# A change to a kernel

A Trainium2 kernel in raw Bass. Each change is traced through the code before it is run; then its result is given, and at the end why.

## The kernel

This version passes the check below. Parts that the changes do not touch are left out, as marked.

~~~python
from contextlib import ExitStack
import concourse.bass as bass
from concourse import mybir
F32 = mybir.dt.float32
F32R = mybir.dt.float32r
BF16 = mybir.dt.bfloat16
I32 = mybir.dt.int32
U8 = mybir.dt.uint8
ALU = mybir.AluOpType
ACT = mybir.ActivationFunctionType
AX_X = mybir.AxisListType.X
P = 128
# ... lines 13 to 15 left out
def each(engine, first, end, body):
    if end - first == 1:
        body(first)
    elif end > first:
        with engine.Fori(first, end) as i:
            body(i)
# ... lines 22 to 29 left out
def gated_cross_attention_and_moe(
    nc, x, ctx, mask, g_xattn, g_ffn, Wq, bq, Wk, bk, Wv, bv, Wo, bo,
    gate_w, W1, b1, W2, b2, sW1, sb1, sW2, sb2, out,
):
    B, SQ, D = x.shape
    SK = ctx.shape[1]
    H = 16
    DH = D // H
    E, _, F = W1.shape
    NT = B * SQ // P
    TB = SQ // P
    C = D // P
    FC = F // P
    HC = H // C
    CTX = B * SK
    SCALE = float(DH) ** -0.5
    HK = H * SK
    CHUNKS, NPAIR = [], 0
    for j in range(0, HK, P):
        h0, h1 = j // SK, (min(j + P, HK) - 1) // SK + 1
        CHUNKS.append((h0, h1, NPAIR, min(P, HK - j)))
        NPAIR += h1 - h0
    NCH = len(CHUNKS)
    PARTS = ((0, 4), (4, 8), (8, NCH))
    FIRST = 3
    PAIRS = H // 2
# ... lines 56 to 62 stand in the diff
    NB = NT - NA
    NR = (TOP * NT * P + E * (P - 1)) // P
    TILES = NA + NR + NB
    R0, R1 = NA, NA + NR
    PH = E + 2
# ... lines 68 to 75 stand in the diff
    rows_v = rows.rearrange("(t p) d -> t p d", p=P)
    y_v = routed_y.rearrange("(t p) d -> t p d", p=P)
    chunked = lambda w: w.rearrange("(c p) n -> p c n", p=P)
    W1_v = W1.rearrange("e (c p) f -> e p c f", p=P)
    W2_v = W2.rearrange("e (c p) h -> e p c h", p=P)
    with ExitStack() as stack:
        def sb(name, shape, dt=F32, where=stack):
            return where.enter_context(nc.sbuf_tensor(name, shape, dt))
        def sem(name):
            return stack.enter_context(nc.semaphore(name))
# ... lines 86 to 93 left out
        stage2 = sb("stage2", [P, FC, D])
        ident = sb("ident", [P, P])
        ones = sb("ones", [P, P], BF16)
        before = sb("before", [P, P], BF16)
# ... lines 98 to 128 left out
        kstack = a("kstack", [P, GROUPED, C, CTX], F32R)
        kd = a("kd", [P, 2, GROUPED, C, 2, SK], F32R)
        kT = kd[:].rearrange("p n g c h k -> p (n g c h k)").rearrange("p (s c n) -> p s c n", s=2, c=C)
        qstack = a("qstack", [P, 2, GROUPED, C, P], F32R)
        vals = x2[0:SK].rearrange("k t d -> k (t d)")[:, NT * D - B * H * (DH + 1):].rearrange(
            "k (h b d) -> k h b d", b=B, d=DH + 1)
        spread_v = a("spread_v", [P, NPAIR, B, DH + 1])
        early = stage1[:].rearrange("p c f -> p (c f)")
# ... lines 137 to 145 stand in the diff
        rstd = a("rstd", [P, NT])
        nw = a("nw", [P, 3, NT])
        xn = a("xn", [P, 2, D])
# ... lines 149 to 151 left out
        prob = front[:, 0:H * SK].rearrange("p (h k) -> p h k", k=SK)
        probT = a("probT", [P, NCH, P])
# ... lines 154 to 189 left out
        half = sb("half", [P, 2, NT])
        ps = stack.enter_context(nc.psum_tensor("ps", [P, 8, 512], F32))
        HG = (6, 6, 4)
        p_s12 = ps[:, 0:2, 0:HG[0] * SK].rearrange("p n (h k) -> p n h k", k=SK)
        p_s3 = ps[:, 2, 0:HG[2] * SK].rearrange("p (h k) -> p h k", k=SK)
        H12 = HG[0] + HG[1]
        BANK_PAIRS = HG[0] // 2
        part_bank = (3, 4, 3)
        p_in = ps[:, 5, 0:D]
# ... lines 199 to 205 stand in the diff
        p_x = ps[:, 5, 0:D].rearrange("p (c q) -> p c q", q=P)
        p_place = ps[:, 7, 0:(NT + 1) * E].rearrange("p (t e) -> p t e", e=E)
# ... lines 208 to 214 stand in the diff
            stage1_in stage2_in b1_in b2_in w1h_in w2h_in split_w1 split_w2 w1_ready w2_ready
            xT_ps xT_hi xT_lo h_ps h_add h_act hT_ps hT_hi hT_lo y_ps y_mid y_sum y_done y_stored
            g_mid out_ready out_stored""".split()
        S = {n: sem(n) for n in names}
# ... lines 219 to 222 left out
        def qrow(t, part, c):
            return qT[:, bass.ds(t % 2, 1), part, c, :].rearrange("p o q -> p (o q)")
        def stacked(row, g):
# ... lines 226 to 231 stand in the diff
        def _(sp):
            sp.dma_start(ctx_r[:, 0:NCT - 1, :],
                         ctx_v[0:(NCT - 1) * P, :].rearrange("(t p) d -> p t d", p=P)).then_inc(S["ctx_in"], 16)
# ... lines 235 to 237 left out
            sp.dma_start(xres[:, 0:FIRST, :], x_v[:, 0:FIRST, :]).then_inc(S["x_in0"], 16)
# ... lines 239 to 243 left out
            def load_rows(i, parity, kind):
                if not isinstance(i, int) or i >= 2:
                    sp.wait_ge(S["xT_ps"], i - 1)
                if kind == "routed":
                    src = rows_v[bass.ds(i - R0, 1)].rearrange("o p d -> (o p) d")
                else:
                    src = x2[:, bass.ds(i if kind == "early" else i - NR, 1), :].rearrange("p o d -> p (o d)")
                sp.dma_start(xrow[:, parity, :], src).then_inc(xrow_in[parity], 16)
            def move_keys():
                sp.wait_ge(S["k_zero"], 1)
                sp.wait_ge(S["kT_sb"], 2 * C)
                for g in range(GROUPED):
                    sp.dma_start(stacked(0, g), keys_of(0, g)).then_inc(S["k_stacked"], 16)
                sp.wait_ge(S["kT_lo"], 2 * C)
                for g in range(GROUPED // 2):
                    sp.dma_start(stacked(1, g), keys_of(1, g)).then_inc(S["k_stacked"], 16)
            def move_queries(t, parity):
                sp.wait_ge(S["q_sb"], t + 1)
                met(sp)
                there = q_moved_to[bass.ds(t, 1)].rearrange("o p s c q -> (o p) s c q")
                sp.dma_start(there, qT[:, parity]).then_inc(S["q_moved"], 16)
                if not isinstance(t, int) or t >= 2:
                    sp.wait_ge(S["s_ps"], t - 1)
                sp.wait_ge(S["q_moved"], 16 * t + 16)
                for row, part in enumerate((0, 0, 1)):
                    sp.dma_start(qstack[row * ROWS:(row + 1) * ROWS, parity, :, :, :].bitcast(F32),
                                 there[:, part].rearrange("(g r) c q -> r g c q", r=ROWS)
# ... lines 271 to 276 left out
            sp.wait_ge(S["ones_set"], 1)
# ... lines 278 to 285 left out
            SHARE = -(-NR // NB)
            for n in range(NB):
# ... lines 288 to 290 left out
                part = rows_v[n * SHARE:min((n + 1) * SHARE, NR)]
                sp.dma_start(part.rearrange("t p d -> p t d"), zeros[:].unsqueeze(1).to_broadcast(
                    [P, part.shape[0], D])).then_inc(S["rows_zeroed"], 16)
# ... lines 294 to 303 left out
            each(sp, 0, NT // 2 - 1, store_pair)
# ... lines 305 to 311 left out
        def _(pool):
            def load_w1(p, src):
                pool.dma_start(stage1[:], src).then_inc(S["stage1_in"], 16)
            def load_w2(p, src):
                pool.dma_start(stage2[:], src).then_inc(S["stage2_in"], 16)
            sW1_v, sW2_v = chunked(sW1), chunked(sW2)
            pool.memset(ident[:], 0.0).then_inc(S["consts"], 1)
            pool.memset(ones[:], 1.0).then_inc(S["consts"], 1)
# ... lines 320 to 326 stand in the diff
            pool.affine_select(out=ident[:], in_=ident[:], compare_op=ALU.not_equal, fill=1.0, base=0,
                               pattern=[[-1, P]], channel_multiplier=1).then_inc(S["consts"], 1)
            pool.affine_select(out=before[:], in_=before[:], compare_op=ALU.is_gt, fill=0.0, base=0,
# ... lines 330 to 350 stand in the diff
            pool.dma_start(kstack[ONE:ONE + 1, :, :], mask.rearrange("b k -> (b k)").unsqueeze(0).unsqueeze(0).to_broadcast(
                [1, PAIRS, CTX])).then_inc(S["mask_in"], 16)
# ... lines 353 to 359 stand in the diff
                some = slice(half * (GROUPED // 2), (half + 1) * (GROUPED // 2))
                one = [P, PAIRS // 2, 2, SK]
                pool.tensor_tensor(
                    kd[:, b % 2, some, :, :, :].rearrange("p g c h k -> p (g c) h k"),
                    kstack[:, some, :, b * SK:(b + 1) * SK].bitcast(F32).rearrange("p g c k -> p (g c) k"
                                                                                 ).unsqueeze(2).to_broadcast(one),
                    headsel[:].unsqueeze(1).unsqueeze(3).to_broadcast(one), ALU.mult
                ).then_inc(S["kd_ready"], 1)
            def normal(t):
                pool.wait_ge(S["ln_newton"], 4 * (1 + (t >= FIRST) + (t >= NT // 2)))
                pool.wait_ge(S["xn_ready"], t)
                pool.wait_ge(S["xnT_ps"], t - 1)
                pool.tensor_scalar(xn[:, t % 2, :], xres[:, t, :], mv[:, t, 0:1], rstd[:, t:t + 1],
                                   ALU.subtract, ALU.mult).then_inc(S["xn_ready"], 1)
            def add_bo(t0, t1):
                pool.wait_ge(S["bo_scaled"], 1)
                pool.wait_ge(S["xn_ready"], t1)
                pool.tensor_tensor(xres[:, t0:t1, :], xres[:, t0:t1, :],
                                   bo_bc[:].unsqueeze(1).to_broadcast([P, t1 - t0, D]), ALU.add
                                   ).then_inc(S["bo_added"], t1 - t0)
            def normal_two(t):
# ... lines 381 to 384 left out
                pool.tensor_scalar(x2row[:], xres[:, t, :], mv2[:, 0:1], nw2[:, 3:4], ALU.subtract, ALU.mult
# ... lines 386 to 400 left out
            def load_quarter_2(s, src, q):
                pool.dma_start(quarter_2(stage2, q), quarter_2(src, q)).then_inc(S["stage2_in"], 16)
# ... lines 403 to 408 left out
            def split_quarter_2(p, q):
                pool.wait_ge(S["stage2_in"], 64 * p + 64)
                pool.wait_ge(S["w2h_in"], 64 * p + 64)
                pool.tensor_tensor(quarter_2(w2hl[:, p, :, D:2 * D], q), quarter_2(stage2, q),
# ... lines 413 to 422 left out
            def split_w2(p, s):
# ... lines 424 to 426 left out
                pool.tensor_tensor(both[:, :, D:2 * D], stage2[:], both[:, :, 0:D].bitcast(F32),
# ... lines 428 to 440 left out
                pool.sem_inc(S["w2_ready"], 1)
            shared_b = (sb1.partition_broadcast(P), sb2.partition_broadcast(P))
            expert_b = lambda e: (b1[bass.ds(e, 1), :].rearrange("o f -> (o f)").partition_broadcast(P),
# ... lines 444 to 496 stand in the diff
                    normal_two(t - 2)
                if 5 <= t + 4 < NT:
                    normal(t + 4)
                if 2 <= t // 2 + 2 < B:
                    key_diag(t // 2 + 2, t % 2)
                if 5 <= t + 4 < NT:
                    add_bo(t + 4, t + 5)
# ... lines 504 to 509 stand in the diff
                    load_quarter_2(0, sW2_v, t - 5)
                    split_quarter_1(0, t - 5)
                if t == 9:
                    pool.wait_ge(S["split_w1"], 4)
                    ready_1(0)
                    load_b1(1, expert_b(0)[0])
                    load_b2(1, expert_b(0)[1])
                if 9 <= t < 13:
                    load_quarter_1(1, first_w1, t - 9)
                    split_quarter_2(0, t - 9)
                if t == 13:
                    pool.wait_ge(S["split_w2"], 4)
                    ready_2(0)
                if 13 <= t < 15:
                    load_quarter_2(1, first_w2, t - 13)
            for t in range(NT + 2):
                step(t)
# ... lines 527 to 539 left out
            pool.iota(tile_i[:], pattern=[[1, TILES], [0, PH - 1]], base=0, channel_multiplier=0).then_inc(S["tiles_set"], 1)
# ... lines 541 to 580 left out
        def _(pe):
            mm = nc.tensor.matmul
            pe.wait_ge(S["consts"], 9)
            pe.wait_ge(S["zero_set"], 1)
            pe.wait_ge(S["ctx_in"], 32)
            for k in range(NCT):
                n = min(P, CTX - k * P)
                dst = ps[:, k, :]
# ... lines 589 to 594 left out
            for n in range(2):
                pe.wait_ge(S["ctxT_sb"], (-(-HALF // P), NCT)[n])
                for co in range(C):
                    for ci in range(C):
                        last = mm(ps[:, k_banks[C * n + co], 0:HALF], wk[:, ci, co * P:(co + 1) * P],
# ... lines 600 to 605 stand in the diff
                        last = mm(dst[:, (b % 2) * D:(b % 2 + 1) * D], ctxT[:, ci, b * SK:(b + 1) * SK], wv[:, ci, :],
# ... lines 607 to 612 stand in the diff
                                               ident[0:E, 0:E])
                last.then_inc(S["gT_ps"], 1)
            def turn_rows(i, parity):
# ... lines 616 to 625 left out
            def up(i, p, s):
                pe.wait_ge(S["w1_ready"], p + 1)
                pe.wait_ge(S["xT_lo"], i + 1)
                for n in range(2):
                    if not isinstance(i, int) or i >= 1:
                        pe.wait_ge(S["h_add"], 2 * i - 1 + n)
                    part = lambda w, c: w[:, bass.ds(s, 1), c, n * (F // 2):(n + 1) * (F // 2)].rearrange(
                        "p o f -> p (o f)")
                    for c in range(C):
                        mm(p_h[:, n, :], xTh[:, c, :], part(w1l, c), start=c == 0, stop=False)
                        mm(p_h[:, n, :], xTh[:, c, :], part(w1h, c), start=False, stop=False)
                        last = mm(p_h[:, n, :], xTl[:, c, :], part(w1h, c), start=False, stop=c == C - 1)
                    last.then_inc(S["h_ps"], 1)
            def down(i, p, s):
                pe.wait_ge(S["w2_ready"], p + 1)
                if not isinstance(i, int) or i >= 1:
                    pe.wait_ge(S["y_sum"], i)
                for c in range(FC):
                    if c % (FC // 2) == 0:
                        pe.wait_ge(S["hT_lo"], 2 * i + 1 + c // (FC // 2))
                    part = lambda n: w2hl[:, bass.ds(s, 1), c, 0:n].rearrange("p o f -> p (o f)")
                    mm(p_y, hTh[:, c, :], part(2 * D), start=c == 0, stop=False)
                    last = mm(p_y[:, 0:D], hTl[:, c, :], part(D), start=False, stop=c == FC - 1)
                last.then_inc(S["y_ps"], 1)
            def norm_in(t, parity, bank=p_wo):
                pe.wait_ge(S["xn_ready"], t + 1)
                for c in range(C):
                    last = nc.tensor.transpose(bank[:, c * P:(c + 1) * P], xn[:, parity, c * P:(c + 1) * P], ident[:])
                last.then_inc(S["xnT_ps"], 1)
            def queries(t):
                pe.wait_ge(S["xnT_sb"], t + 1)
                for co in range(C):
                    for ci in range(C):
                        last = mm(p_in[:, co * P:(co + 1) * P], wq[:, ci, co * P:(co + 1) * P], xnT[:, ci, :],
                                  start=ci == 0, stop=ci == C - 1)
                last.then_inc(S["q_ps"], 1)
            def scores(t, parity):
                if not isinstance(t, int) or t >= 1:
                    pe.wait_ge(S["p_sub"], t)
                pe.wait_ge(q_stacked[parity], 48 * (t // 2) + 48)
                b = t // TB
                pe.wait_ge(S["kd_ready"], 2 * b + 2)
                for j in range(PAIRS):
                    c, g = j // GROUPED, j % GROUPED
                    last = mm(ps[:, j // BANK_PAIRS, (j % BANK_PAIRS) * 2 * SK:(j % BANK_PAIRS + 1) * 2 * SK],
# ... lines 671 to 673 left out
                last.then_inc(S["s_ps"], 1)
            def turn_probs(t, g):
                if g == 0:
                    pe.wait_ge(S["p_exp"], t + 1)
                    if not isinstance(t, int) or t >= 1:
                        pe.wait_ge(S["pt_sb"], 3 * t)
                if g == 2:
                    pe.wait_ge(S["pt_sb"], 3 * t + 1)
# ... lines 682 to 686 left out
                last.then_inc(S["pt_ps"], 1)
            def attend(t, j0, j1):
# ... lines 689 to 693 left out
                g = [n for n, (a0, a1) in enumerate(PARTS) if a0 < j1 <= a1][0]
                pe.wait_ge(S["pt_sb"], 3 * t + g + 1)
                for j in range(j0, j1):
                    h0, h1, at, n = CHUNKS[j]
                    last = mm(p_o[:, h0:h1, :], probT[0:n, j, :],
                              spread_v[0:n, at:at + h1 - h0, bass.ds(t // TB, 1), :].rearrange("k n o d -> k (n o) d"),
                              start=False, stop=j == NCH - 1)
                if j1 == PARTS[g][1]:
                    last.then_inc(S["pv_part"], 1)
            def turn_heads(t):
                pe.wait_ge(S["o_norm"], t + 1)
                if not isinstance(t, int) or t >= 1:
# ... lines 706 to 709 left out
            def project(t):
                pe.wait_ge(S["oT_sb"], t + 1)
                for c in range(C):
                    last = mm(p_wo, oT[:, c, :], wo[:, c, :], start=c == 0, stop=c == C - 1)
# ... lines 714 to 719 left out
            def route_logits(t):
                pe.wait_ge(S["x2T_sb"], t + 1)
                for c in range(C):
                    last = mm(p_l, x2T[:, c, :], gateT[:, c, :], start=c == 0, stop=c == C - 1)
                last.then_inc(S["l_ps"], 1)
            def step(t, parity):
                known = isinstance(t, int)
                ok = lambda u: not known or 0 <= u < NT
                if ok(t - 3):
                    pe.wait_ge(S["q_sb"], t + 3 if ok(t + 2) else NT)
                    route_logits(t - 3)
                if known and t == 0:
                    pe.wait_ge(S["gate_w_in"], 16)
                    pe.wait_ge(S["q_sb"], 3)
# ... lines 734 to 740 left out
                if known and t == NT - 1:
# ... lines 742 to 746 left out
                if ok(t - 1):
                    pe.wait_ge(S["xnT_sb"], t + 4 if ok(t + 3) else NT)
                    turn_heads(t - 1)
                if ok(t - 2):
                    if ok(t - 3):
                        pe.wait_ge(S["l_sb"], t - 2)
                    if known and t == NT - 1:
                        pe.wait_ge(S["xT_lo"], 1)
# ... lines 755 to 764 stand in the diff
                        pe.wait_ge(S["x2T_sb"], t - 1)
                    if known and t == 0:
                        pe.wait_ge(S["gT_sb"], 1)
# ... lines 768 to 770 left out
                if ok(t):
                    attend(t, 4, 8)
                    attend(t, 8, NCH)
                if known and t == NT - 1:
# ... lines 775 to 779 left out
            values((0, 1))
            pe.wait_ge(S["q_sb"], 1)
            norm_in(1, 1, p_in)
# ... lines 783 to 797 stand in the diff
            for t in range(NT - 3, NT + 3):
                step(t, t % 2)
            def places():
                pe.wait_ge(S["chosen_set"], 1)
                mm(p_place, before[:], chosen[:], start=True, stop=False)
                for u in range(NT):
                    last = mm(p_place[:, u + 1:NT + 1, :], ones[:],
                              chosen[:, u:u + 1, :].to_broadcast([P, NT - u, E]), start=False, stop=u == NT - 1)
                last.then_inc(S["rank_ps"], 1)
            def phase_at(i):
                if isinstance(i, int) and i < R0:
                    return 0, 0
                if isinstance(i, int) and i >= R1:
# ... lines 811 to 813 left out
            def tile(i, parity, now=None, last=None, between=None):
                known = isinstance(i, int)
                turn_hidden(i - 1)
                if not known or i < TILES:
# ... lines 818 to 820 left out
                if not known or i < TILES - 1:
# ... lines 822 to 833 left out
        def _(act):
# ... lines 835 to 843 left out
            def keys_hi(m):
                act.wait_ge(S["kT_ps"], m + 1)
                n, co = m // C, m % C
                act.activation(kT[:, 0, co, n * CTX // 2:(n + 1) * CTX // 2], ps[:, k_banks[m], 0:CTX // 2],
                               ACT.Identity, bias=bkT[:, co:co + 1]).then_inc(S["kT_sb"], 1)
            def deviations(part, t0, t1):
                act.wait_ge(S["ln_mv"], t1)
                act.activation(lnv[:, t0:t1], mv[:, t0:t1, 1], ACT.Ln, bias=eps[:, 0:1]).then_inc(S["ln_log"], 1)
                act.wait_ge(S["ln_log"], part + 1)
                act.activation(rstd[:, t0:t1], lnv[:, t0:t1], ACT.Exp, scale=-0.5).then_inc(S["ln_rstd"], 1)
            def norm_in(t, bank=p_wo):
                act.wait_ge(S["xnT_ps"], t + 1)
                act.activation(xnT[:].rearrange("p c q -> p (c q)"), bank, ACT.Copy).then_inc(S["xnT_sb"], 1)
            def queries(t):
                act.wait_ge(S["q_ps"], t + 1)
                if not isinstance(t, int) or t >= 2:
                    act.wait_ge(S["q_moved"], 16 * (t - 1))
# ... lines 861 to 863 left out
                last.then_inc(S["q_hi"], 1)
            def exponent(t):
                act.wait_ge(S["p_sub"], t + 1)
                act.activation(front[:, 0:H * SK], front[:, 0:H * SK], ACT.Exp, scale=SCALE).then_inc(S["p_exp"], 1)
            def turned_probs(t, g):
                act.wait_ge(S["pt_ps"], 3 * t + g + 1)
                if not isinstance(t, int) or t >= 1:
                    act.wait_ge(S["pv_part"], 3 * t + g - 2)
                j0, j1 = PARTS[g]
                act.activation(probT[:, j0:j1, :], ps[:, part_bank[g], 0:(j1 - j0) * P].rearrange(
                    "p (j q) -> p j q", q=P), ACT.Copy).then_inc(S["pt_sb"], 1)
            def turned_heads(t):
                act.wait_ge(S["oT_ps"], t + 1)
                act.activation(oT[:].rearrange("p c q -> p (c q)"), p_wo, ACT.Copy).then_inc(S["oT_sb"], 1)
            def rows_hi(i):
                act.wait_ge(S["xT_ps"], i + 1)
                act.activation(xTh, p_x, ACT.Copy).then_inc(S["xT_hi"], 1)
            def turned_x2(t):
                act.wait_ge(S["x2T_ps"], t + 1)
                if not isinstance(t, int) or t >= 1:
                    act.wait_ge(S["l_ps"], t)
                act.activation(x2T[:].rearrange("p c q -> p (c q)"), p_in, ACT.Copy).then_inc(S["x2T_sb"], 1)
            def deviation(t):
# ... lines 887 to 896 left out
                act.activation(nw2[:, 2:3], nw2[:, 1:2], ACT.Identity, scale=nw2[:, 0:1], bias=one_half[:, 0:1]
                               ).then_inc(S["nw_c"], 1)
                act.wait_ge(S["nw_c"], t + 1)
# ... lines 900 to 906 stand in the diff
                if isinstance(t, int) and t == NT - 1:
                    rows_hi(0)
                if ok(t):
                    turned_probs(t, 0)
                    turned_probs(t, 1)
                if ok(t - 1):
                    turned_heads(t - 1)
                if ok(t - 2):
                    turned_x2(t - 2)
                if ok(t):
                    turned_probs(t, 2)
                if ok(t + 3):
                    queries(t + 3)
                if ok(t + 1):
                    exponent(t + 1)
                if ok(t - 1):
                    deviation(t - 1)
            for m in range(C):
                keys_hi(m)
# ... lines 926 to 938 stand in the diff
            act.dma_start(xres[:, FIRST:NT // 2, :], x_v[:, FIRST:NT // 2, :]).then_inc(S["x_in1"], 16)
# ... lines 940 to 953 stand in the diff
                for n in range(2):
                    act.wait_ge(S["hT_ps"], 2 * i + n + 1)
                    act.activation(hTh[:, n * (FC // 2):(n + 1) * (FC // 2), :], p_hT[:, n, :, :],
                                   ACT.Copy).then_inc(S["hT_hi"], 1)
# ... lines 958 to 964 left out
            def tile(i, store=False):
                known = isinstance(i, int)
                if not known or i >= 1:
# ... lines 968 to 970 left out
                if not known or i < TILES:
                    gelu(i)
                if not known or i < TILES - 1:
# ... lines 974 to 978 left out
            each(act, 2, R0 + 2, tile)
            each(act, R0 + 2, R1 + 2, lambda i: tile(i, True))
            each(act, R1 + 2, TILES - 1, tile)
# ... lines 982 to 984 left out
        def _(dve):
# ... lines 986 to 990 left out
            dve.memset(vals[:, :, :, DH:DH + 1], 1.0)
            dve.wait_ge(S["consts"], 8)
            ts(iota_far[:], iota_i[:], -FAR, None, ALU.add).then_inc(S["far_set"], 1)
            for k in range(NCT):
                n = min(P, CTX - k * P)
                dve.wait_ge(S["ctxT_ps"], k + 1)
                dve.tensor_copy(ctxT[:, :, k * P:k * P + n],
                                ps[:, k, 0:C * P].rearrange("p (c q) -> p c q", q=P)[:, :, 0:n]
                                ).then_inc(S["ctxT_sb"], 1)
            def statistics(t0, t1):
                for t in range(t0, t1):
                    dve.bn_stats(stats[:, t, :], xres[:, t, :]).then_inc(S["ln_stats"], 1)
            def moments(t0, t1):
                for t in range(t0, t1):
                    dve.wait_ge(S["ln_stats"], t + 1)
                    dve.bn_aggr(mv[:, t, :], stats[:, t, :]).then_inc(S["ln_mv"], 1)
            def keys_lo(m):
                dve.wait_ge(S["kT_sb"], m + 1)
                n, co = m // C, m % C
                part = slice(n * CTX // 2, (n + 1) * CTX // 2)
                stt(kT[:, 1, co, part], ps[:, k_banks[m], 0:CTX // 2], bkT[:, co:co + 1],
                    kT[:, 0, co, part].bitcast(F32), ALU.add, ALU.subtract).then_inc(S["kT_lo"], 1)
            def values(n):
                src = ps[0:SK, v_banks[n], :]
                dve.wait_ge(S["v_ps"], n + 1)
                tt(vals[:, :, 2 * n:2 * n + 2, 0:DH].rearrange("k h b d -> k b h d"),
                   src.rearrange("k (b h d) -> k b h d", b=2, d=DH),
                   bv_bc[0:SK, :].rearrange("k (h d) -> k h d", d=DH).unsqueeze(1).to_broadcast([SK, 2, H, DH]),
                   ALU.add).then_inc(S["v_sb"], 1)
            def newton(part, t0, t1):
                dve.wait_ge(S["ln_rstd"], part + 1)
                n = 4 * part
                tt(nw[:, 0, t0:t1], rstd[:, t0:t1], rstd[:, t0:t1], ALU.mult).then_inc(S["ln_newton"], 1)
                dve.wait_ge(S["ln_newton"], n + 1)
                stt(nw[:, 1, t0:t1], mv[:, t0:t1, 1], EPS, nw[:, 0, t0:t1], ALU.add, ALU.mult
                    ).then_inc(S["ln_newton"], 1)
                dve.wait_ge(S["ln_newton"], n + 2)
                ts(nw[:, 2, t0:t1], nw[:, 1, t0:t1], -0.5, 1.5, ALU.mult, ALU.add).then_inc(S["ln_newton"], 1)
                dve.wait_ge(S["ln_newton"], n + 3)
                tt(rstd[:, t0:t1], rstd[:, t0:t1], nw[:, 2, t0:t1], ALU.mult).then_inc(S["ln_newton"], 1)
                dve.wait_ge(S["ln_newton"], n + 4)
# ... lines 1032 to 1035 left out
            def norm_in(t):
                if t >= 2:
                    dve.wait_ge(S["xnT_ps"], t - 1)
                ts(xn[:, t % 2, :], xres[:, t, :], mv[:, t, 0:1], rstd[:, t:t + 1], ALU.subtract, ALU.mult
                   ).then_inc(S["xn_ready"], 1)
            def queries_lo(t):
                dve.wait_ge(S["q_hi"], t + 1)
# ... lines 1043 to 1045 left out
                last.then_inc(S["q_sb"], 1)
            def score_max(t):
                dve.wait_ge(S["s_ps"], t + 1)
                dve.tensor_reduce(smax[:, 0:H12].rearrange("p (n h) -> p n h", n=2), p_s12, AX_X, ALU.max)
                dve.tensor_reduce(smax[:, H12:H], p_s3, AX_X, ALU.max).then_inc(S["s_max"], 1)
            def score_sub(t):
                if not isinstance(t, int) or t >= 1:
                    dve.wait_ge(S["pt_ps"], 3 * t)
                dve.wait_ge(S["s_max"], t + 1)
                tt(prob[:, 0:H12, :].rearrange("p (n h) k -> p n h k", n=2), p_s12,
                   smax[:, 0:H12].rearrange("p (n h) -> p n h", n=2).unsqueeze(3).to_broadcast([P, 2, HG[0], SK]),
                   ALU.subtract)
                tt(prob[:, H12:H, :], p_s3, smax[:, H12:H].unsqueeze(2).to_broadcast([P, HG[2], SK]),
                   ALU.subtract).then_inc(S["p_sub"], 1)
            def normalise(t):
                dve.wait_ge(S["pv_part"], 3 * t + 3)
                dve.reciprocal(rsum[:], p_o[:, :, DH]).then_inc(S["o_sum"], 1)
                if not isinstance(t, int) or t >= 1:
                    dve.wait_ge(S["oT_ps"], t)
                dve.wait_ge(S["o_sum"], t + 1)
                tt(o_n[:].rearrange("p (h d) -> p h d", d=DH), p_o[:, :, 0:DH],
                   rsum[:].unsqueeze(2).to_broadcast([P, H, DH]), ALU.mult).then_inc(S["o_norm"], 1)
            def residual(t):
                dve.wait_ge(S["wo_ps"], t + 1)
                if not isinstance(t, int):
                    met(dve)
                dve.wait_ge(S["bo_added"], t + 1)
                stt(row(xres, t), p_wo, tgate[:, 0:1], row(xres, t), ALU.mult, ALU.add).then_inc(S["x1_mid"], 1)
# ... lines 1074 to 1078 left out
                if not isinstance(t, int) or t >= 1:
# ... lines 1080 to 1085 left out
            def hidden_lo(i):
                for n in range(2):
                    dve.wait_ge(S["hT_hi"], 2 * i + n + 1)
                    part = slice(n * (FC // 2), (n + 1) * (FC // 2))
                    tt(hTl[:, part, :], p_hT[:, n, :, :], hTh[:, part, :].bitcast(F32), ALU.subtract
# ... lines 1091 to 1100 left out
            def step(t):
                ok = lambda u: not isinstance(t, int) or 0 <= u < NT
                if ok(t - 3):
                    keep_logits(t - 3)
                if isinstance(t, int) and t == NT - 1:
                    rows_lo(0)
                if isinstance(t, int) and t == NT:
                    add_b1(0, 0)
                if ok(t + 1):
                    score_max(t + 1)
                if ok(t + 1):
                    score_sub(t + 1)
                if ok(t + 3):
                    queries_lo(t + 3)
                if ok(t - 1):
                    residual(t - 1)
# ... lines 1117 to 1128 stand in the diff
            for m in range(C):
                keys_lo(m)
            newton(0, 0, FIRST)
            norm_in(0)
# ... lines 1133 to 1139 stand in the diff
            dve.wait_ge(S["bv_in"], 16)
# ... lines 1141 to 1157 stand in the diff
            for t in range(3):
                step(t)
            each(dve, 3, NT - 4, step)
            for t in range(NT - 4, NT + 3):
                step(t)
# ... lines 1163 to 1167 left out
            bc = lambda ap: ap.unsqueeze(2).to_broadcast([P, NT, E])
            far = iota_far[:].unsqueeze(1).to_broadcast([P, NT, E])
# ... lines 1170 to 1172 left out
            for k in range(TOP):
# ... lines 1174 to 1176 left out
                then(tt(rt[:], rt[:], far, ALU.mult))
                then(dve.tensor_reduce(pick[:, k, :], rt[:], AX_X, ALU.min))
                then(tt(hot[:, k, :, :], far, bc(pick[:, k, :]), ALU.is_equal))
                if k == 0:
                    then(stt(lg2[:], hot[:, 0, :, :], -1e30, logits[:], ALU.mult, ALU.add))
# ... lines 1182 to 1184 left out
            def result(i, s, kind):
# ... lines 1186 to 1188 left out
                if kind == "routed":
                    if not isinstance(i, int) or i > R0:
                        dve.wait_ge(S["y_stored"], 16 * (i - R0))
                if kind == "late" and i == R1:
                    dve.wait_ge(S["y_stored"], 16 * NR)
                tt(yrow[:], p_y[:, D:2 * D], ysum[:], ALU.add).then_inc(S["y_sum"], 1)
                if kind != "routed":
                    t = i if kind == "early" else i - NR
                    dve.wait_ge(S["y_sum"], i + 1)
                    if isinstance(t, int) and t == NT - 1:
                        dve.wait_ge(S["out_ready"], NT)
                    stt(row(xres, t), yrow[:], tgate[:, 1:2], row(xres, t), ALU.mult, ALU.add
                        ).then_inc(S["y_done"], 1)
            def phase_at(i):
                if isinstance(i, int) and i < R0:
                    return 0
                if isinstance(i, int) and i >= R1:
                    return (PH - 1) % 2
                return dve.value_load(phase_of[0:1, bass.ds(i, 1)], min_val=0, max_val=PH - 1) % 2
            def combine(t):
                dve.wait_ge(g_in[t // 2], 16 * 2 * TOP)
                dve.wait_ge(S["y_done"], min(t + 1, NT - 1))
                for k in range(TOP):
                    if k == 1:
                        dve.wait_ge(S["g_mid"], t + 1)
                    stt(xres[:, t, :], gath[:, t, k, :], share[:, k, t:t + 1], xres[:, t, :], ALU.mult, ALU.add
                        ).then_inc(S["g_mid"] if k == 0 else S["out_ready"], 1)
            COMBINED = ((), (0, 1), (2, 3, 4), (5, 6, 7), (8, 9, 10), (11, 12), (13, 14, 15))
            assert len(COMBINED) == NB
            def tile(i, kind, now=None, last=None, combined=(), between=None):
                known = isinstance(i, int)
# ... lines 1220 to 1291 left out
~~~

## The check

Each version is built for the chip and then run in the instruction-level simulator with its race detector on. The run must end, and the outputs must be finite and agree with the reference within bounds. A version can fail by a data race, a semaphore race, a deadlock, NaN or inf, wrong values, a read of memory that it has not written, or a refusal by the build. The simulator fills memory that was never written with NaN and refuses most reads of bytes that still belong to an earlier tile.

## Change 1, to the kernel above

~~~diff
--- before.py
+++ after.py
@@ -56,7 +56,14 @@
     ROWS = 2 * DH
     ONE = 3 * ROWS
     GROUPED = P // ROWS
-    GROUPS = ((0, 2), (2, B))
+    BH = B // 2
+    WIDE = BH * (DH + 1)
+    PER = 512 // WIDE
+    SETS = [(n * PER, min((n + 1) * PER, NPAIR)) for n in range(-(-NPAIR // PER))]
+    PAIR_OF = [(j, h) for j, (h0, h1, _, _) in enumerate(CHUNKS) for h in range(h0, h1)]
+    MID = P
+    SHIFTED = 2 * P + SK + 3
+    assert len(SETS) == 4 and MID + max(j * P - h * SK for j, h in PAIR_OF) + P <= SHIFTED
     assert (P, TB, C, HC * DH) == (128, 2, 2, P) and MASKED * SCALE == -1e30
     TOP = 2
     NA = NT // 2 + 1
@@ -68,8 +75,6 @@
     rows = nc.dram_tensor("routed_x", (NR * P, D), F32, kind="Internal").ap()
     routed_y = nc.dram_tensor("routed_y", (NR * P, D), F32, kind="Internal").ap()
     q_moved_to = nc.dram_tensor("moved_q", (NT, P, 2, C, P), F32, kind="Internal").ap()
-    v_moved_to = [nc.dram_tensor(f"moved_v{n}", (HK, (b1 - b0) * (DH + 1)), F32, kind="Internal").ap()
-                  for n, (b0, b1) in enumerate(GROUPS)]
     x_v = x.rearrange("b (j p) d -> p (b j) d", p=P)
     out_v = out.rearrange("b (j p) d -> p (b j) d", p=P)
     ctx_v = ctx.rearrange("b k d -> (b k) d")
@@ -137,9 +142,7 @@
         ctxT = early[:, 0:C * CTX].rearrange("p (c n) -> p c n", c=C)
         wk = early[:, C * CTX:C * CTX + C * D].rearrange("p (c n) -> p c n", c=C)
         wv = stage2[:, 0:C, :]
-        compact = stage2[:].rearrange("p c d -> p (c d)")[:, C * D:C * D + NCH * B * (DH + 1)].rearrange(
-            "p (j n) -> p j n", j=NCH)
-        pairmask = a("pairmask", [P, NPAIR])
+        shifted = stage2[:].rearrange("p c d -> p (c d)")[:, C * D:C * D + SHIFTED]
         stats = xrow[:, 1, 0:NT * 6].rearrange("p (t n) -> p t n", n=6)
         mv = a("mv", [P, NT, 2])
         lnv = a("lnv", [P, NT])
@@ -199,7 +202,7 @@
         p_l = ps[:, 5, 0:E]
         p_wo = ps[:, 6, 0:D]
         p_o = ps[:, 7, 0:H * (DH + 1)].rearrange("p (h d) -> p h d", d=DH + 1)
-        k_banks, v_banks = (0, 1, 2, 7), (3, 4, 6, 7)
+        k_banks, v_banks, sel_banks = (0, 1, 2, 7), (0, 1, 2, 0), (3, 4, 6, 7)
         p_h = ps[:, 0:2, :]
         p_hT = ps[:, 2:4, :].rearrange("p n (c q) -> p n c q", q=P)
         p_y = ps[:, 4, :]
@@ -208,7 +211,7 @@
         names = """consts x_in0 x_in1 x_in2 ctx_in wk_in wv_in wq_in wo_in bk_in bq_in mask_in gate_w_in bv_in bo_in zero_set rows_zeroed gate_tanh
             ctxT_ps ctxT_sb kT_ps kT_sb kT_lo gates_in v_ps v_sb gT_ps gT_sb
             ln_stats ln_mv ln_log ln_rstd ln_newton far_set
-            k_stacked k_stacked_act k_zero ones_set sel_set q_moved kd_ready xn_ready xnT_ps xnT_sb q_ps q_hi q_sb s_ps s_max p_sub p_exp pt_ps pt_sb pv_part v_moved v_back v_spread
+            k_stacked k_stacked_act k_stacked_pool k_zero ones_set sel_set q_moved kd_ready xn_ready xnT_ps xnT_sb q_ps q_hi q_sb s_ps s_max p_sub p_exp pt_ps pt_sb pv_part v_sel v_spread v_spread_act
             o_sum o_norm oT_ps oT_sb wo_ps x1_mid st2_done mv2_done ln2_log r2_done
             nw_a nw_b nw_c nw_d bo_scaled bo_added x2_ready x2_out x2T_ps x2T_sb l_ps l_sb
             route tiles_set chosen_set rank_ps share_in share_tanh tables_set slots_set scattered
@@ -226,6 +229,11 @@
             return kstack[row * ROWS:(row + 1) * ROWS, g, :, :].bitcast(F32)
         def keys_of(part, g):
             return kT[g * ROWS:(g + 1) * ROWS, part, :, :].bitcast(F32)
+        def spread_of(half, n):
+            q0, q1 = SETS[n]
+            deep = CHUNKS[PAIR_OF[q1 - 1][0]][3]
+            return (spread_v[0:deep, q0:q1, half * BH:(half + 1) * BH, :].rearrange("k q b d -> k q (b d)"),
+                    ps[0:deep, sel_banks[n], 0:(q1 - q0) * WIDE].rearrange("k (q n) -> k q n", n=WIDE))
         def met(engine):
             engine.wait_ge(S["zero_set"], 1)
         @block.sync
@@ -320,7 +328,7 @@
             pool.memset(before[:], 1.0).then_inc(S["consts"], 1)
             pool.memset(headmask[:], 1.0).then_inc(S["consts"], 1)
             pool.memset(headsel[:], MASKED).then_inc(S["consts"], 1)
-            pool.memset(pairmask[:], 1.0).then_inc(S["consts"], 1)
+            pool.memset(shifted, 0.0).then_inc(S["consts"], 1)
             pool.memset(earlier[:], 1.0).then_inc(S["consts"], 1)
             pool.iota(iota_i[:], pattern=[[1, E]], base=0, channel_multiplier=0).then_inc(S["consts"], 1)
             pool.wait_ge(S["consts"], 8)
@@ -330,21 +338,13 @@
                                pattern=[[1, P]], channel_multiplier=-1).then_inc(S["consts"], 1)
             pool.affine_select(out=headmask[:], in_=headmask[:], compare_op=ALU.is_ge, fill=0.0, base=0,
                                pattern=[[-DH, HC]], channel_multiplier=1).then_inc(S["consts"], 1)
-            for j, (h0, h1, at, _) in enumerate(CHUNKS):
-                m = pairmask[:, at:at + h1 - h0]
-                ge = pool.affine_select(out=m, in_=m, compare_op=ALU.is_ge, fill=0.0, base=j * P - h0 * SK,
-                                        pattern=[[-SK, h1 - h0]], channel_multiplier=1)
-            ge.then_inc(S["consts"], 1)
+            pool.affine_select(out=shifted, in_=shifted, compare_op=ALU.not_equal, fill=1.0, base=MID,
+                               pattern=[[-1, SHIFTED]], channel_multiplier=1).then_inc(S["consts"], 1)
             pool.affine_select(out=earlier[:], in_=earlier[:], compare_op=ALU.is_gt, fill=0.0, base=0,
                                pattern=[[1, E], [-1, E]], channel_multiplier=0).then_inc(S["consts"], 1)
             pool.wait_ge(S["consts"], 13)
             pool.affine_select(out=headmask[:], in_=headmask[:], compare_op=ALU.is_ge, fill=0.0, base=DH - 1,
                                pattern=[[DH, HC]], channel_multiplier=-1).then_inc(S["consts"], 1)
-            for j, (h0, h1, at, _) in enumerate(CHUNKS):
-                m = pairmask[:, at:at + h1 - h0]
-                le = pool.affine_select(out=m, in_=m, compare_op=ALU.is_ge, fill=0.0, base=(h0 + 1) * SK - 1 - j * P,
-                                        pattern=[[SK, h1 - h0]], channel_multiplier=-1)
-            le.then_inc(S["consts"], 1)
             pool.memset(kstack[:].bitcast(F32), 0.0).then_inc(S["k_zero"], 1)
             pool.memset(qstack[:].bitcast(F32), 1.0).then_inc(S["ones_set"], 1)
             pool.wait_ge(S["k_zero"], 1)
@@ -353,7 +353,7 @@
             pool.dma_start(bv_bc[:], bv.partition_broadcast(P)).then_inc(S["bv_in"], 16)
             pool.dma_start(gate_r, gate_w).then_inc(S["gate_w_in"], 16)
             pool.dma_start(bo_bc[:], bo.partition_broadcast(P)).then_inc(S["bo_in"], 16)
-            pool.wait_ge(S["consts"], 15)
+            pool.wait_ge(S["consts"], 14)
             def key_diag(b, half):
                 if b >= 2:
                     pool.wait_ge(S["s_ps"], TB * (b - 1))
@@ -444,53 +444,24 @@
                                   b2[bass.ds(e, 1), :].rearrange("o f -> (o f)").partition_broadcast(P))
             expert_w1 = lambda e: W1_v[bass.ds(e, 1)].rearrange("o p c f -> p (o c) f")
             expert_w2 = lambda e: W2_v[bass.ds(e, 1)].rearrange("o p c f -> p (o c) f")
+            pool.wait_ge(S["kT_sb"], 2 * C)
+            for g in range(GROUPED):
+                pool.dma_start(stacked(2, g), keys_of(0, g)).then_inc(S["k_stacked_pool"], 16)
             pool.wait_ge(S["zero_set"], 1)
             pool.wait_ge(S["mask_in"], 16)
             pool.wait_ge(S["sel_set"], 1)
-            def values_out(n):
-                b0, b1 = GROUPS[n]
-                pool.wait_ge(S["v_sb"], b1 // 2)
-                pool.dma_start(v_moved_to[n].rearrange("(h k) m -> k h m", k=SK),
-                               vals[:, :, b0:b1, :].rearrange("k h b d -> k h (b d)")).then_inc(S["v_moved"], 16)
-            def values_back(n):
-                b0, b1 = GROUPS[n]
-                pool.wait_ge(S["v_moved"], 16 * n + 16)
-                part = slice(b0 * (DH + 1), b1 * (DH + 1))
-                full = NCH - 1
-                pool.dma_start(compact[:, 0:full, part], v_moved_to[n][0:full * P].rearrange("(j r) m -> r j m", r=P)
-                               ).then_inc(S["v_back"], 16)
-                pool.dma_start(compact[0:HK - full * P, full, part], v_moved_to[n][full * P:HK]).then_inc(S["v_back"], 16)
-            def values_spread(n):
-                b0, b1 = GROUPS[n]
-                pool.wait_ge(S["v_back"], 32 * n + 32)
-                wide = (b1 - b0) * (DH + 1)
-                for j, (h0, h1, at, rows_of) in enumerate(CHUNKS):
-                    if j == NCH - 1:
-                        pool.wait_ge(S["v_spread"], NCH * n + j)
-                    pool.tensor_tensor(
-                        spread_v[0:rows_of, at:at + h1 - h0, b0:b1, :].rearrange("r w b d -> r w (b d)"),
-                        compact[0:rows_of, j, b0 * (DH + 1):b1 * (DH + 1)].unsqueeze(1).to_broadcast(
-                            [rows_of, h1 - h0, wide]),
-                        pairmask[0:rows_of, at:at + h1 - h0].unsqueeze(2).to_broadcast([rows_of, h1 - h0, wide]),
-                        ALU.mult).then_inc(S["v_spread"], 1)
-                pool.wait_ge(S["v_spread"], NCH * n + NCH)
-            values_out(0)
+            pool.wait_ge(S["k_stacked_pool"], 16 * GROUPED)
             pool.wait_ge(S["k_stacked"], 16 * (GROUPED + GROUPED // 2))
-            pool.wait_ge(S["k_stacked_act"], 16 * (GROUPED + GROUPED // 2))
+            pool.wait_ge(S["k_stacked_act"], 16 * (GROUPED // 2))
             key_diag(0, 0)
             key_diag(0, 1)
-            values_back(0)
-            values_spread(0)
-            values_out(1)
             pool.wait_ge(S["gate_tanh"], 1)
             pool.wait_ge(S["bo_in"], 16)
             pool.tensor_tensor(bo_bc[:], bo_bc[:], tgate[:, 0:1].to_broadcast([P, D]), ALU.mult).then_inc(S["bo_scaled"], 1)
             key_diag(1, 0)
             key_diag(1, 1)
-            values_back(1)
             normal(4)
             add_bo(0, 5)
-            values_spread(1)
             first_w1, first_w2 = W1_v[0], W2_v[0]
             def step(t):
                 if t >= 2:
@@ -504,6 +475,9 @@
                 if t == 0:
                     load_b1(0, shared_b[0])
                     load_b2(0, shared_b[1])
+                if t == 1:
+                    pool.wait_ge(S["v_spread"], len(SETS))
+                    pool.wait_ge(S["v_spread_act"], len(SETS))
                 if 1 <= t < 5:
                     load_quarter_1(0, sW1_v, t - 1)
                 if 5 <= t < 9:
@@ -600,6 +574,10 @@
                                   ctxT[:, ci, n * HALF:(n + 1) * HALF], start=ci == 0, stop=ci == C - 1)
                     last.then_inc(S["kT_ps"], 1)
             def values(batches):
+                if batches[0] < 6:
+                    pe.wait_ge(S["kT_lo"], batches[0] // 2 + 1)
+                else:
+                    pe.wait_ge(S["v_sb"], 1)
                 for b in batches:
                     dst = ps[0:SK, v_banks[b // 2], :]
                     for ci in range(C):
@@ -607,6 +585,19 @@
                                   start=ci == 0, stop=ci == C - 1)
                     if b % 2:
                         last.then_inc(S["v_ps"], 1)
+            def place_values(half):
+                pe.wait_ge(S["v_sb"], BH // 2 * (half + 1))
+                for n, (q0, q1) in enumerate(SETS):
+                    if half:
+                        pe.wait_ge(S["v_spread_act" if n < 2 else "v_spread"], n % 2 + 1)
+                    for q in range(q0, q1):
+                        j, h = PAIR_OF[q]
+                        rows_of, at = CHUNKS[j][3], MID + j * P - h * SK
+                        last = mm(ps[0:rows_of, sel_banks[n], (q - q0) * WIDE:(q - q0 + 1) * WIDE],
+                                  shifted[0:SK, at:at + rows_of],
+                                  vals[:, h, half * BH:(half + 1) * BH, :].rearrange("k b d -> k (b d)"),
+                                  start=True, stop=True)
+                    last.then_inc(S["v_sel"], 1)
             def turn_gate():
                 for c in range(C):
                     last = nc.tensor.transpose(p_in[:, c * E:(c + 1) * E], gate_r[:, c * P:(c + 1) * P],
@@ -755,10 +746,6 @@
                     turn_x2(t - 2)
                 if ok(t):
                     turn_probs(t, 2)
-                    if known and t == 0:
-                        pe.wait_ge(S["v_spread"], NCH)
-                    if known and t == 2:
-                        pe.wait_ge(S["v_spread"], 2 * NCH)
                     attend(t, 0, 4)
                 if ok(t + 3):
                     if ok(t - 2):
@@ -783,15 +770,20 @@
             queries(1)
             values((2, 3))
             values((4, 5))
+            values((6, 7))
             pe.wait_ge(S["kT_lo"], 2 * C)
-            values((6, 7))
+            pe.wait_ge(S["consts"], 14)
+            place_values(0)
             pe.wait_ge(S["q_sb"], 2)
             norm_in(2, 0, p_in)
             queries(2)
             pe.wait_ge(S["v_sb"], B // 2)
             pe.wait_ge(S["ones_set"], 1)
             scores(0, 0)
+            place_values(1)
             pe.wait_ge(S["wo_in"], 16)
+            pe.wait_ge(S["v_spread"], len(SETS))
+            pe.wait_ge(S["v_spread_act"], len(SETS))
             for t in range(3):
                 step(t, t % 2)
             in_pairs(pe, 3, NT - 3, step)
@@ -900,7 +892,7 @@
                 act.activation(nw2[:, 3:4], nw2[:, 2:3], ACT.Copy, scale=r2[:, 0:1]).then_inc(S["nw_d"], 1)
             def step(t):
                 ok = lambda u: not isinstance(t, int) or 0 <= u < NT
-                if isinstance(t, int) and t == 1:
+                if isinstance(t, int) and t == 2:
                     deviations(2, NT // 2, NT)
                 if ok(t + 3):
                     norm_in(t + 3)
@@ -926,13 +918,10 @@
             deviations(0, 0, FIRST)
             for m in range(C, 2 * C):
                 keys_hi(m)
-            act.wait_ge(S["k_zero"], 1)
-            act.wait_ge(S["kT_sb"], 2 * C)
-            for g in range(GROUPED):
-                act.dma_start(stacked(2, g), keys_of(0, g)).then_inc(S["k_stacked_act"], 16)
             norm_in(0, p_in)
             act.wait_ge(S["bq_in"], 16)
             queries(0)
+            act.wait_ge(S["k_zero"], 1)
             act.wait_ge(S["kT_lo"], 2 * C)
             for g in range(GROUPED // 2, GROUPED):
                 act.dma_start(stacked(1, g), keys_of(1, g)).then_inc(S["k_stacked_act"], 16)
@@ -940,14 +929,22 @@
             norm_in(1, p_in)
             queries(1)
             act.dma_start(wo[:], chunked(Wo)).then_inc(S["wo_in"], 16)
+            def spread_values(half, n):
+                act.wait_ge(S["v_sel"], len(SETS) * half + n + 1)
+                act.activation(*spread_of(half, n), ACT.Copy).then_inc(S["v_spread_act"], 1)
+            spread_values(0, 0)
+            spread_values(0, 1)
             norm_in(2, p_in)
             queries(2)
             act.dma_start(xres[:, NT // 2:NT, :], x_v[:, NT // 2:NT, :]).then_inc(S["x_in2"], 16)
             deviations(1, FIRST, NT // 2)
             exponent(0)
+            spread_values(1, 0)
+            spread_values(1, 1)
             step(0)
             step(1)
-            each(act, 2, NT - 3, step)
+            step(2)
+            each(act, 3, NT - 3, step)
             for t in range(NT - 3, NT + 2):
                 step(t)
             def hidden_hi(i):
@@ -1117,12 +1114,16 @@
                 if ok(t):
                     normalise(t)
                 if isinstance(t, int) and t == 0:
-                    statistics_late()
-            def statistics_late():
-                dve.wait_ge(S["x_in2"], 16)
-                statistics(NT // 2, NT)
-                moments(NT // 2, NT)
-                newton(2, NT // 2, NT)
+                    dve.wait_ge(S["x_in2"], 16)
+                    statistics(NT // 2, 3 * NT // 4)
+                if isinstance(t, int) and t == 1:
+                    statistics(3 * NT // 4, NT)
+                    moments(NT // 2, NT)
+                if isinstance(t, int) and t == 2:
+                    newton(2, NT // 2, NT)
+            def spread_values(half, n):
+                dve.wait_ge(S["v_sel"], len(SETS) * half + n + 1)
+                dve.tensor_copy(*spread_of(half, n)).then_inc(S["v_spread"], 1)
             dve.wait_ge(S["x_in0"], 16)
             statistics(0, FIRST)
             moments(0, FIRST)
@@ -1133,7 +1134,7 @@
             for m in range(C, 2 * C):
                 keys_lo(m)
             norm_in(1)
-            dve.wait_ge(S["consts"], 15)
+            dve.wait_ge(S["consts"], 14)
             dve.tensor_reduce(headsel[0:ONE], headmask[0:ONE].rearrange("p (g h) -> p h g", h=2), AX_X, ALU.add
                               ).then_inc(S["sel_set"], 1)
             queries_lo(0)
@@ -1141,17 +1142,21 @@
             values(0)
             queries_lo(1)
             norm_in(2)
-            dve.wait_ge(S["x_in1"], 16)
-            statistics(FIRST, NT // 2)
             values(1)
             values(2)
             values(3)
+            spread_values(0, 2)
+            spread_values(0, 3)
+            dve.wait_ge(S["x_in1"], 16)
+            statistics(FIRST, NT // 2)
+            moments(FIRST, NT // 2)
             queries_lo(2)
-            moments(FIRST, NT // 2)
+            score_max(0)
+            score_sub(0)
+            spread_values(1, 2)
+            spread_values(1, 3)
             newton(1, FIRST, NT // 2)
             norm_in(3)
-            score_max(0)
-            score_sub(0)
             dve.wait_ge(S["gate_tanh"], 1)
             dve.wait_ge(S["gT_ps"], 1)
             dve.tensor_copy(gateT[:], p_in[:, 0:C * E].rearrange("p (c e) -> p c e", e=E)).then_inc(S["gT_sb"], 1)
~~~

### Trace

1. The diff, hunk by hunk.
 - Constants: GROUPS goes; BH, WIDE, PER, SETS, PAIR_OF, MID, SHIFTED and an assert come.
 - The DRAM tensors `moved_v{n}` go.
 - `compact` (stage2) and `pairmask` go; `shifted` is a view of stage2 behind wv.
 - v_banks become (0, 1, 2, 0), sel_banks (3, 4, 6, 7). Semaphores v_moved and v_back go; k_stacked_pool, v_sel and v_spread_act come.
 - `spread_of` gives destination and PSUM source.
 - Pool: memset and affine_select on shifted; the consts total falls from 15 to 14; keys row 2 moves from act to Pool; values_out, values_back and values_spread go; waits appear at step 1.
 - PE: waits in `values`, new `place_values`, changed order, waits before step 0.
 - Act: row 2 DMAs go, spread_values for sets 0 and 1, deviations(2) at step 2, step 2 peeled.
 - DVE: spread_values for sets 2 and 3, statistics divided over steps 0 to 2, prologue reordered.

2. Sizes. C = 2 and P = 128 give D = 256; H = 16, DH = 16, HC = 8. ROWS = 32, ONE = 96, GROUPED = 4, PAIRS = 8. TB = 2 and four value pairs (batches up to 7) give B = 8, NT = 16. BH = 4, WIDE = 68, PER = 7. The assert needs four sets, so NPAIR is 22 to 28. SK is not printed. HG[0]*SK ≤ 512 gives SK ≤ 85; PARTS has a third part (8, NCH), probT for it shares bank 3 with at most 4 chunks, so NCH is 9 to 12. CTX/2 ≤ 512. SK = 64 would give no straddling (NPAIR 16), so SK is another value. For SK = 77, HK = 1232, NCH = 10, NPAIR = 16 + 9 = 25 less coinciding edges (128j a multiple of 77: none for j < 10), so 25. SETS = (0,7), (7,14), (14,21), (21,25). 7*68 = 476 ≤ 512, inside one bank.

3. Is the selection matrix right? shifted[p, i] = 1 where 128 + p - i = 0, that is i = p + 128. With at = 128 + jP - h*SK, shifted[k, at + r] is 1 where k = jP + r - h*SK, so output row r receives value row k of head h exactly when chunk row jP + r belongs to head h. Others receive zero. Smallest at: jP - h*SK is at least -(P-1), so at ≥ 1. The largest is bounded by the assert: jP - h*SK ≤ SK - 1, 128 + 76 + 128 = 332 ≤ 2*128 + 77 + 3 = 336. This matches the removed compact-times-mask product.

4. Does shifted fit and stay intact? stage2 has FC*D columns; shifted starts at C*D = 512 and takes 336, within the former compact of 10*8*17 = 1360. wv covers columns 0 to 511. Stage2 is next loaded by load_quarter_2 at Pool step 5. x2-backed vals: x2 rows 0..SK, the last B*H*17 = 2176 columns of NT*D = 4096, tiles 7.5 onward. x2 is written by tile later.

5. Stage1 holds ctxT and wk. load_quarter_1 starts at t = 1 and overwrites them. PE reads ctxT in values(6,7), before place_values(0). At t = 1 Pool waits v_spread = 4 and v_spread_act = 4, which follow all v_sel, which follow those matmuls. Closed.

6. Pool constants. The visible incs before the wait of 8: ident, ones, before, headmask, headsel, shifted, earlier, iota = 8. Then ident, before, headmask, shifted, earlier selects = 13. The wait of 13 passes, headmask again = 14. DVE waits 8, PE waits 9, DVE waits 14, Pool waits 14. PE's `consts` 9 sits ahead of ident use; with Pool completions in order, ident's select is ninth, as before. The shifted memset precedes a wait of 8, its select comes after. place_values waits 14.

7. wv writes: stage2[:, 0:C] is loaded elsewhere; disjoint columns from shifted.

8. Dtype of the matmul: shifted is F32 and vals F32, as are other fp32 operands in probT/spread_v. Stationary [SK, rows_of], moving [SK, 4*17 = 68]. vals[:, h, half*4:half*4+4, :] is contiguous in b and d, so the rearrangement is legal. Start partition 0. Matching contraction 77. Good. fp32 selection by 1.0 is exact enough.

9. start=True on seven slices of one bank. Each clears bits of the whole bank, but every slice is one complete matmul, so data survives. Rows: a chunk of rows_of < 128 writes fewer partitions. For the last chunk rows_of = 1232 - 1152 = 80. In set 3 pairs q 21..24: chunk 8 begins at 1024 (h 13 to 14) and chunk 9 at 1152 (h 14, 15). Pair counts per chunk: j0 h0-1 (2), j1 128-255 h1-3 (3), j2 256-383 h3-4 (2), j3 384-511 h4-6 (3), j4 512-639 h6-8 (3), j5 640-767 h8-9 (2), j6 768-895 h9-11 (3), j7 896-1023 h11-13 (3), j8 1024-1151 h13-14 (2), j9 h14-15 (2). Total 25. Set 3 = q21, q22 (chunk 8), q23, q24 (chunk 9).

10. `deep = CHUNKS[PAIR_OF[q1 - 1][0]][3]` = 80 for set 3. The copy writes spread_v[0:80, 21:25]. Chunk 8 reads `spread_v[0:n, at:at + h1 - h0, ...]` with n = 128 in `attend`, at = 21. Are rows 80 to 127 of q21, q22 written? PE does write PSUM rows 80 to 127 for these, but spread_of does not copy them. No other writer of spread_v is printed; values_spread formerly wrote rows 0:128 of chunk 8. Could SK differ so set 3 holds only the last chunk? A last set starting at q = 21 would need chunk NCH-1 to start at 21 or earlier, or the last chunk full.

11. Test other SK. If HK = 16*SK is a multiple of 128, SK is a multiple of 8 and deep = 128 always. The number of pairs is then 16 + (NCH-1) - coinciding edges. SK = 72: HK = 1152, NCH = 9, coincidences at 128j multiple of 72 (j = 9 only is the end), so 24 pairs, deep 128, SHIFTED = 331, the maximum 128 + (jP - h*SK) + 128 where the offset is at most 64 = 320. SK = 80: HK = 1280, NCH = 10, edges at 640: NPAIR = 16 + 9 - 1 = 24. So the fault depends on SK, which no printed line fixes directly. Evidence: `min(P, HK - j)`, `CHUNKS` rows_of and `compact[0:HK - full * P, full, part]` handle a partial last chunk; `n = min(P, CTX - k * P)` handles CTX not a multiple of 128; and `pe.wait_ge(S["ctx_in"], 32)` with `ctx_r[:, 0:NCT - 1, :]` loaded apart suggests, without showing it, that CTX = 8*SK is not a multiple of 128, so SK is likely not a multiple of 16.

12. Further evidence: HK = 16*SK, partial exactly when SK is not a multiple of 8. The name says flamingo; SHIFTED = 2P + SK + 3 has a "+3" that looks like rounding the width to a multiple of 4: 77 + 3 = 80, 72 + 3 = 75 would not round. `compact[0:HK - full * P, full, part]` with full = NCH - 1 was coded separately, and the old Pool code waited on the last chunk separately, `if j == NCH - 1`. For SK below 64 and an odd value, NCH would fall: NCH ≥ 9 demands SK ≥ 65, so the candidates are 65 to 85.

13. Is the missing region harmless by memory overlap? For SK = 65, HK = 1040, NCH = 9, last chunk 16 rows; NPAIR = 16 + 8 = 24; set 3 = q21..23, chunk 8 has h 15 only (1024 // 65 = 15), so chunk 7 again lies in set 3. Any partial last chunk has at most two or three pairs: with NPAIR 24, the last chunk would have to begin at 21, thus three pairs, impossible for a chunk holding under 128 rows ending at a head edge unless SK < 64. With NPAIR = 25, four pairs. So the set always contains a full chunk beside the partial one. Rows deep to 127 of chunk NCH-2 pairs stay unwritten. Whether line 98 to 128 or 154 to 189 overlay spread_v is unseen; a prior memset is not printed.

14. Remaining orders. values((0,1)) in bank 0 waits kT_lo 1, (2,3) bank 1 waits 2, (4,5) bank 2 waits 3, (6,7) bank 0 waits v_sb 1. keys m = 3 in bank 7 waits kT_lo 4 before placement. scores(0) writes banks 0 to 2 after v_sb 4. place_values(1) waits act 1, 2 for sets 0, 1 and DVE 1, 2 for sets 2, 3: half 0 frees the banks. Set 2's bank 6 and set 3's bank 7: p_wo is used by norm_in after the waits of 4. Act's exponent(0) needs p_sub, DVE score_sub(0) follows queries_lo(2), PE queries(2) follows place_values(0), which itself waits only for v_sb 2, behind PE's waits for kT_lo 4 and consts 14. DVE spread(0, 2) waits v_sel 3; no cycle. DVE statistics(8..16) in steps 0 and 1, moments at 1, newton at 2, act deviations(2) in step 2 before DVE newton(2); Pool normal(8) occurs at step t = 4. Closed.

15. Weighing. The riskiest proven place is spread_of(half, 3): rows from deep upward of the full chunk in the last set are never copied, yet attend(t, 8, NCH) reads 128 rows. Under the simulator this is a read of unwritten memory, NaN, on every schedule if SK is not a multiple of 8. The refusal or NaN meets the first such matmul in PE step 0. The residual doubt is SK and an unseen fill of spread_v; no order fault was found. The forecast is a read of never-written bytes.

Verdict before the run: it reads memory that it has not written, or goes out of bounds (chance of passing: 17 in 100).

### Result

The version read memory that it had not written, or went out of bounds.

~~~text
RuntimeError: Attempt to read data for sbuf tensor spread_v (id: 49) accessed memory that's partially uninitialized
~~~

## Trying a fix

Step 10 found it: the message's `spread_v` is filled by `spread_of` only to `deep`, the last chunk's height, though set 3 also holds a full chunk. A repair must copy P rows, so `place_values` must also write P rows, lest unwritten PSUM rows be copied.

~~~diff
--- before.py
+++ after.py
@@ -232,7 +232,6 @@
         def spread_of(half, n):
             q0, q1 = SETS[n]
-            deep = CHUNKS[PAIR_OF[q1 - 1][0]][3]
-            return (spread_v[0:deep, q0:q1, half * BH:(half + 1) * BH, :].rearrange("k q b d -> k q (b d)"),
-                    ps[0:deep, sel_banks[n], 0:(q1 - q0) * WIDE].rearrange("k (q n) -> k q n", n=WIDE))
+            return (spread_v[:, q0:q1, half * BH:(half + 1) * BH, :].rearrange("k q b d -> k q (b d)"),
+                    ps[:, sel_banks[n], 0:(q1 - q0) * WIDE].rearrange("k (q n) -> k q n", n=WIDE))
         def met(engine):
             engine.wait_ge(S["zero_set"], 1)
@@ -593,7 +592,7 @@
                     for q in range(q0, q1):
                         j, h = PAIR_OF[q]
-                        rows_of, at = CHUNKS[j][3], MID + j * P - h * SK
-                        last = mm(ps[0:rows_of, sel_banks[n], (q - q0) * WIDE:(q - q0 + 1) * WIDE],
-                                  shifted[0:SK, at:at + rows_of],
+                        at = MID + j * P - h * SK
+                        last = mm(ps[:, sel_banks[n], (q - q0) * WIDE:(q - q0 + 1) * WIDE],
+                                  shifted[0:SK, at:at + P],
                                   vals[:, h, half * BH:(half + 1) * BH, :].rearrange("k b d -> k (b d)"),
                                   start=True, stop=True)
~~~

Every pair now gets P rows in PSUM and in `spread_v`, so `attend` reads only written bytes. Past the last head the selection columns are zero, and the assert already bounds `at + P` by SHIFTED. Counts and waits are unchanged. The first failure may hide a later fault, such as a race in the reordered steps or in a left-out line, but the traced waits close. Chance of passing: 84 in 100.

The patched version passed the check.

The run confirms the repair inside the reordered program; it was not run on a chip. It cures the fault and keeps the whole change. The two hunks were not tested apart. Three wordings need correcting. `deep` is the last chunk's height in set 3 alone. "A repair must copy P rows" is too strong: copies divided by chunk, each with its own height as in the old `values_spread`, would also fill all that `attend` reads. "unwritten PSUM rows" is doubtful: the last set's bank 7 had held key products, so those rows would be stale, and the need to write them is unproven.

## Why change 1 failed

The rule that decides the case, that every byte a matmul reads must have been written, comes from the message and the stated check. Before the change `values_spread` kept it chunk by chunk: each write took `spread_v[0:rows_of, ...]` with that chunk's own height. By the code a chip would be harmed too (not run): probabilities would multiply leftover bytes instead of values and zeros.

The trace in hindsight. The forecast was right. Step 10 decided it, and step 9's pair counts, on which it rests, recount to 25. Steps 2 to 4 and 8 to 10 took numbers from an assumed SK = 77; steps 11 to 13 argued that a partial last chunk always shares its set with a full one, but could not exclude SK = 72, where nothing would be missing. The result settles that doubt and the one about an unseen fill of `spread_v`: neither saved the version. The ordering closures of step 14 are not contradicted, since the patched version passes and changes no wait.

To carry over. When per-chunk writes are regrouped into batched copies, compare each batch's partition extent with the extent every consumer reads for every chunk inside it, above all in the batch where a partial last chunk follows a full one.
